# A change to a kernel

A Trainium2 kernel in raw Bass. Each change is traced through the code before it is run; then its result is given, and at the end why.

## The inputs

From the reference program:

~~~python
kernel_name = 'mk_decoder_postln_d4_seqx_r4_60b82e'
~~~

The reference program's inputs, by name, type and shape:

~~~text
x: float32 [8, 100, 256]
ctx_1024: float32 [8, 361, 256]
mask_SxS_bc0: bool [100, 100]
mask_Bx1xSxS2_ik0: int32 [8, 1, 100, 361]
L0_attn_Wq: float32 [256, 256]
L0_attn_Wk: float32 [256, 256]
L0_attn_Wv: float32 [256, 256]
L0_attn_Wo: float32 [256, 256]
L0_xattn_Wq: float32 [256, 256]
L0_xattn_bq: float32 [256]
L0_xattn_Wk: float32 [256, 256]
L0_xattn_bk: float32 [256]
L0_xattn_Wv: float32 [256, 256]
L0_xattn_bv: float32 [256]
L0_xattn_Wp: float32 [256, 256]
L0_xattn_bp: float32 [256]
L0_ffn_weight: float32 [256, 256]
L0_ffn_ln_gamma: float32 [256]
L0_ffn_ln_beta: float32 [256]
L1_attn_w_in: float32 [1024, 256]
L1_attn_w_conv: float32 [512, 1, 4]
L1_attn_w_xproj: float32 [96, 512]
L1_attn_w_dt: float32 [512, 64]
L1_attn_b_dt: float32 [512]
L1_attn_A_log: float32 [512, 16]
L1_attn_D: float32 [512]
L1_attn_w_out: float32 [256, 512]
L1_xattn_Wq: float32 [256, 1024]
L1_xattn_bq: float32 [1024]
L1_xattn_Wk: float32 [256, 1024]
L1_xattn_bk: float32 [1024]
L1_xattn_Wv: float32 [256, 1024]
L1_xattn_bv: float32 [1024]
L1_xattn_Wo: float32 [1024, 256]
L1_xattn_bo: float32 [256]
L1_ffn_wq: float32 [256, 256]
L1_ffn_wk: float32 [256, 256]
L1_ffn_wv: float32 [256, 256]
L1_ffn_wp: float32 [256, 256]
L1_ffn_wo: float32 [256, 256]
L1_ffn_ln1_g: float32 [256]
L1_ffn_ln1_b: float32 [256]
L1_ffn_ln2_g: float32 [256]
L1_ffn_ln2_b: float32 [256]
L1_ffn_sel_w: float32 [256, 32]
L1_ffn_keys: float32 [32, 256, 128]
L1_ffn_values: float32 [32, 128, 256]
L2_attn_norm_w: float32 [256]
L2_attn_Wq: float32 [256, 256]
L2_attn_Wk: float32 [256, 256]
L2_attn_Wv: float32 [256, 256]
L2_attn_Wbeta: float32 [8, 256]
L2_attn_bbeta: float32 [8]
L2_attn_Wig: float32 [8, 256]
L2_attn_big: float32 [8]
L2_attn_Wog: float32 [8, 256]
L2_attn_bog: float32 [8]
L2_attn_Wout: float32 [256, 256]
L2_attn_bout: float32 [256]
L2_xattn_Wq: float32 [256, 256]
L2_xattn_Wk: float32 [256, 256]
L2_xattn_Wv: float32 [256, 256]
L2_xattn_hist_W: float32 [256, 512]
L2_xattn_hist_b: float32 [512]
L2_xattn_hist_ln_g: float32 [512]
L2_xattn_hist_ln_b: float32 [512]
L2_xattn_ctx_W1: float32 [512, 128]
L2_xattn_ctx_b1: float32 [128]
L2_xattn_ctx_W2: float32 [128, 1]
L2_xattn_ctx_b2: float32 [1]
L2_xattn_kg_W1: float32 [512, 256]
L2_xattn_kg_b1: float32 [256]
L2_xattn_kg_ln_g: float32 [256]
L2_xattn_kg_ln_b: float32 [256]
L2_xattn_kg_W2: float32 [256, 144]
L2_xattn_kg_b2: float32 [144]
L2_xattn_proj_W: float32 [256, 256]
L2_xattn_proj_b: float32 [256]
L2_ffn_gate_w: float32 [15, 256]
L2_ffn_fc1_w: float32 [15, 512, 256]
L2_ffn_fc1_b: float32 [15, 512]
L2_ffn_geglu_mult: float32 [15, 256]
L2_ffn_fc2_w: float32 [15, 256, 256]
L2_ffn_fc2_b: float32 [15, 256]
L2_ffn_s_fc1_w: float32 [1024, 256]
L2_ffn_s_fc1_b: float32 [1024]
L2_ffn_s_geglu_mult: float32 [512]
L2_ffn_s_fc2_w: float32 [256, 512]
L2_ffn_s_fc2_b: float32 [256]
L3_attn_wqk: float32 [256, 256]
L3_attn_wov: float32 [256, 256]
L3_xattn_W_q: float32 [256, 256]
L3_xattn_W_k: float32 [256, 256]
L3_xattn_W_v: float32 [256, 256]
L3_xattn_W_o: float32 [256, 256]
L3_ffn_g_shared: float32 [256]
L3_ffn_W1_s: float32 [2, 256, 1024]
L3_ffn_b1_s: float32 [2, 1024]
L3_ffn_W2_s: float32 [2, 1024, 256]
L3_ffn_b2_s: float32 [2, 256]
L3_ffn_g_routed: float32 [256]
L3_ffn_W1_r: float32 [8, 256, 1024]
L3_ffn_b1_r: float32 [8, 1024]
L3_ffn_W2_r: float32 [8, 1024, 256]
L3_ffn_b2_r: float32 [8, 256]
L3_ffn_centroids: float32 [256, 8]
~~~

## The kernel

This version passes the check below. Parts that the changes do not touch are left out, as marked.

~~~python
from collections import namedtuple
from contextlib import ExitStack, contextmanager
import numpy as np
import concourse.bass as bass
import concourse.mybir as mybir
F32 = mybir.dt.float32
F32R = mybir.dt.float32r
I32 = mybir.dt.int32
U8 = mybir.dt.uint8
ALU = mybir.AluOpType
ACT = mybir.ActivationFunctionType
AX = mybir.AxisListType
B, S, D = 8, 100, 256
KEYS = 361
P = 128
KT = D // P
TOK = B * S
KROWS = 121
# ... lines 19 to 21 left out
TURN = 4
# ... lines 23 to 54 left out
def stage_sems(nc, names, looped=False):
# ... lines 56 to 71 left out
def norm_sum_vector(dve, st, s, y, x_b, bias, j=0):
# ... lines 73 to 80 left out
def norm_stats_vector(dve, st, s, j=0):
# ... lines 82 to 84 left out
def normalise_vector(dve, st, s, j=0, gain=None, shift=None):
# ... lines 86 to 96 left out
def rstd_pool(pool, st, s, j=0, eps=1e-5):
# ... lines 98 to 101 left out
def store_pool(pool, st, s, x_b, j=0):
    pool.wait_ge(s.xnew_ready, j + 1)
    pool.tensor_copy(x_b, st.xnew[:, j, :]).then_inc(s.x_stored, 1)
def turn_tensor(pe, st, s, bank, j=0):
    pe.wait_ge(s.xnew_ready, j + 1)
    for k in range(KT):
        last = pe.transpose(st.ps[:, bank, k * S:(k + 1) * S], st.xnew[:, j, k * P:(k + 1) * P], st.ident[0:S, 0:S])
    last.then_inc(s.xnew_turned, 1)
def store_scalar(act, st, s, bank, xt_b, j=0):
    act.wait_ge(s.xnew_turned, j + 1)
    act.activation(xt_b, st.ps[:, bank, 0:KT * S].rearrange("p (k t) -> p k t", k=KT), ACT.Copy)
def all_batches(nc, ctx, st, name):
    def sb(n, shape):
        return ctx.enter_context(nc.sbuf_tensor(f"{name}_{n}", shape, F32))
    wide = State()
    wide.ps, wide.ident, wide.minus_half, wide.xnew = st.ps, st.ident, st.minus_half, st.X
    wide.resid = sb("all_resid", [S, B, D])
# ... lines 119 to 128 left out
def attention(nc, st, name, heads, hd, cross, w, bias=None, plus_one=False, mask=None, mask_dram=None,
# ... lines 130 to 138 left out
    groups = heads // pg
# ... lines 140 to 144 left out
    bias = bias or {}
# ... lines 146 to 173 left out
    through = [x for n in sorted(table) for x in table[n] if x[0] not in ("o", "norm")]
    place = {x: c for c, x in enumerate(through)}
    side_bank = lambda x: 6 + place[x] % 2
    with ExitStack() as ctx:
        def sb(n, shape, dt=F32):
            return ctx.enter_context(nc.sbuf_tensor(f"{name}_{n}", shape, dt))
        norm = st if per_turn == TURN else all_batches(nc, ctx, st, f"{name}_heads")
        if norm is not st:
            norm.xnew = sb("xnew", [S, B, D])
# ... lines 183 to 206 left out
            def _(pool):
                pool.memset(probs[:], 0.0).then_inc(s.buffers_cleared, 1)
                pool.memset(vals[:], 0.0).then_inc(s.buffers_cleared, 1)
                if conv:
                    pool.memset(sm[:], 0.0).then_inc(s.buffers_cleared, 1)
                pool.wait_ge(s.buffers_cleared, 3 if conv else 2)
# ... lines 213 to 216 left out
        with turns_of(nc, B // per_turn) as turn, stage_sems(nc, sems + NORM_SEMS, looped=B > per_turn) as s, nc.Block(no_gpsimd_drain=True) as block:
# ... lines 218 to 324 left out
            def _(pe):
                def issue(x):
# ... lines 327 to 344 left out
                    elif kind == "v":
                        t, col = part
                        rows = min(krows, nk - t * krows)
# ... lines 348 to 437 left out
            def _(act):
                def copy_out(x):
# ... lines 440 to 455 left out
                    elif kind == "v":
                        t, col = part
                        rows = min(krows, nk - t * krows)
# ... lines 459 to 496 left out
            def _(dve):
                def copy_out(x):
# ... lines 499 to 508 left out
                    elif kind == "v":
                        t, col = part
                        rows = min(krows, nk - t * krows)
                        dve.tensor_tensor(vals[0:rows, j % nv, t, col:col + vw], st.ps[0:rows, bank, 0:vw], bias["v"][0:rows, col:col + vw],
                                          ALU.add).then_inc(copied, 1)
                    else:
                        resid = norm.resid[:, j, :]
# ... lines 516 to 541 left out
                def maxima(n):
# ... lines 543 to 547 left out
                    rows = score_tile(n)
                    if masked:
# ... lines 550 to 564 left out
                        rows = s_sb[:, n % 2]
# ... lines 566 to 602 left out
def quad_attention(nc, st, name, w, bias=None, plus_one=False, rope=None, mask_dram=None):
    H, HD = 16, 16
    quads = B * QUADS
    T = 3
    rows = [min(KROWS, KEYS - t * KROWS) for t in range(T)]
    S_BANK, T_BANK, O_BANK, SIDE = 0, 4, 6, 7
    HALF = B // 2
    with ExitStack() as ctx:
        def sb(n, shape, dt=F32):
            return ctx.enter_context(nc.sbuf_tensor(f"{name}_{n}", shape, dt))
# ... lines 613 to 633 left out
        with stage_sems(nc, sems + NORM_SEMS) as s, nc.Block(no_gpsimd_drain=True) as block:
# ... lines 635 to 695 left out
                def _(sp):
                    for j in range(B):
                        if j >= 2:
                            sp.wait_ge(s.mask_ready, j - 1)
                        sp.dma_start(mask_i[:, j % 2, :], mask_dram[j]).then_inc((s.mask_loaded0, s.mask_loaded1)[j % 2], 16)
# ... lines 701 to 732 left out
            def _(pe):
                def project(x):
# ... lines 735 to 1020 left out
def self_heads(nc, st, name, w, bias=None, mask=None, conv=None, xT=None, inner=None, between=None):
    H, HD = 16, 16
    G = PER_QUAD
    T_BANK, O_BANK, SIDE = 4, 6, 7
    HALF = B // 2
    AHEAD, STAGED = 3, 3
    LOADED = B - 1
    xT = st.XT if xT is None else xT
    with ExitStack() as ctx:
        def sb(n, shape, dt=F32):
            return ctx.enter_context(nc.sbuf_tensor(f"{name}_{n}", shape, dt))
# ... lines 1032 to 1053 left out
        with stage_sems(nc, sems + NORM_SEMS) as s, nc.Block(no_gpsimd_drain=True) as block:
# ... lines 1055 to 1119 left out
                def _(sp):
                    for j in range(B):
                        if j >= 2:
                            sp.wait_ge(s.conv_ready, G * (j - 1))
                        sp.dma_start(taps[:, j % 2, :], conv.windows(j)).then_inc((s.taps_loaded0, s.taps_loaded1)[j % 2], 16)
# ... lines 1125 to 1144 left out
            def _(pe):
                def project(kind, j, part):
# ... lines 1147 to 1500 left out
def wide_heads(nc, st, name, w, bias):
    H, HD, PAIRS, T = 16, 64, 8, 3
    rows = [min(KROWS, KEYS - t * KROWS) for t in range(T)]
# ... lines 1504 to 1524 left out
    with ExitStack() as ctx:
        def sb(n, shape, dt=F32):
            return ctx.enter_context(nc.sbuf_tensor(f"{name}_{n}", shape, dt))
# ... lines 1528 to 1551 left out
            def _(sp):
                for p in range(pairs):
                    if p >= K_RING:
                        sp.wait_ge(s.scores_ready, p - K_RING + 1)
                    sp.dma_start(kT[:, p % K_RING, :], st.keys64[p]).then_inc(k_loaded[p % K_RING], 16)
# ... lines 1557 to 1793 left out
def l0_ffn(nc, st, dram):
    QB, EPS, LN_EPS = 128.0, 1e-5, 1e-3
    ROUND = 12582912.0
    wt = st.w["f2w"]
    with ExitStack() as ctx:
        def sb(n, shape, dt=F32):
            return ctx.enter_context(nc.sbuf_tensor(f"l0f_{n}", shape, dt))
# ... lines 1801 to 1820 left out
            def _(pe):
                pe.wait_ge(s.ones_set, 1)
                pe.wait_ge(s.wabs_ready, 1)
                pe.matmul(st.ps[:, 0, 0:1], ones[:], wabs[:], start=True, stop=True).then_inc(s.wsum_ready, 1)
# ... lines 1825 to 1864 left out
        with stage_sems(nc, ["xq_turned", "xqT_ready"] + NORM_SEMS) as s, nc.Block(no_gpsimd_drain=True) as block:
            @block.gpsimd
            def _(pool):
                for j in range(B):
                    rstd_pool(pool, wide, s, j)
# ... lines 1870 to 1883 left out
            def _(act):
                for j in range(B):
                    act.wait_ge(s.xq_turned, j + 1)
                    act.activation(xqT[:, j], st.ps[:, j, 0:KT * S].rearrange("p (k t) -> p k t", k=KT), ACT.Copy).then_inc(s.xqT_ready, 1)
                for j in range(B):
                    store_scalar(act, wide, s, j, st.XT[:, :, j, :], j)
            @block.vector
            def _(dve):
                def add(j):
                    dve.wait_ge(s.y_ready, j + 1)
                    dve.scalar_tensor_tensor(wide.resid[:, j, :], st.ps[0:S, j, 0:D], gmax[:, 3:4], st.X[:, j, :],
# ... lines 1895 to 1898 left out
def l1_attn(nc, st, dram):
    DIN, NS, R, TAPS = 512, 16, 64, 4
    M = DIN // P
    HALF = TOK // 2
    pad = TAPS - 1
    w_in = st.w["m_in"].rearrange("p (k n) -> p k n", k=KT)
    w_xp = st.w["m_xproj"].rearrange("p (k n) -> p k n", k=M)
    w_out = st.w["m_out"].rearrange("p (k n) -> p k n", k=M)
    w_conv = st.w["m_conv"].rearrange("p (m j) -> p m j", m=M)
    a_log = st.w["m_alog"].rearrange("p (m n) -> p m n", m=M)
    XTf = st.XT[:].rearrange("p k b t -> p k (b t)")
    with ExitStack() as ctx:
        def sb(n, shape, dt=F32):
            return ctx.enter_context(nc.sbuf_tensor(f"l1a_{n}", shape, dt))
        hs = sb("hs", [P, M, TOK])
# ... lines 1914 to 1993 stand in the diff
                        dve.wait_ge(s.hs_raw, m + 1)
                        acc = hs[:, m, :].rearrange("p (b t) -> p b t", t=S)
                        dve.tensor_scalar(acc, hpad[:, m, :, 0:S], w_conv[:, m, 0:1], None, ALU.mult).then_inc(s.conv_step, 1)
                        for j in range(1, TAPS):
# ... lines 1998 to 2011 stand in the diff
                        dve.wait_ge(s.log_done, m + 1)
# ... lines 2013 to 2024 stand in the diff
            KEY_TILES, KEYS_AHEAD, STAGED, KEY_LAG = 8 * B, 6, 3, 5
            key_sb = sb2("key_sb", [P, STAGED, KEYS])
            w_key = st.w["a4k"].rearrange("p (k n) -> p k n", k=KT)
            key_bank = lambda u: st.ps[:, 2 + u % 2, 0:KEYS]
            dx = sb2("dx", [P, 4, HALF])
            per_pair = 2 * NS
            steps = 2 * M * NS
            groups = steps // 2
            FINISH_LAG = 3
            y_bank = lambda m: st.ps[:, m % 2, 0:HALF]
            key_halves = lambda n: 2 * KEYS_AHEAD + n * 2 * (KEY_TILES - KEYS_AHEAD) // steps
            keys_copied = lambda n: KEYS_AHEAD if n <= KEY_LAG else key_halves(n - KEY_LAG) // 2
            da = lambda n: st.ps[:, 4 + n % 2, 0:HALF]
            on_pool = lambda n: n % 3 == 2
            pool_before = lambda n: n // 3
# ... lines 2040 to 2046 stand in the diff
                key_stored = [s.key_stored0, s.key_stored1, s.key_stored2]
                def step(n):
                    pair, rest = divmod(n, per_pair)
# ... lines 2050 to 2076 stand in the diff
                        sp.wait_ge(key_stored[r], 16 * len(range(r, KEY_TILES, STAGED)))
                @block.gpsimd
                def _(pool):
                    def times_c(n):
                        g = n // 2
                        pool.wait_ge(s.scan_done, n + 1)
                        if n >= DONE:
                            pool.wait_ge(s.sum_done, n - DONE + 1)
                        pool.tensor_tensor(zc[:, n % DONE, :], z(n), rows[:, g % RING, 1, :], ALU.mult).then_inc(s.zc_pool, 1)
                    for n in range(steps):
                        j, i, m, g = step(n)
                        if i == 0:
                            pool.tensor_tensor(dx[:, m, :], delta_h[:, m, j, :], hs_h[:, m, j, :], ALU.mult).then_inc(s.dx_ready, 1)
                            pool.wait_ge(s.dx_ready, j * M + m + 1)
                        if m % 2 == 0:
                            wait_rows(pool, g)
                        if n >= BUFS:
                            pool.wait_ge(s.scan_done, n - BUFS + 1)
                        pool.tensor_tensor(dbx[:, n % BUFS, :], dx[:, m, :], rows[:, g % RING, 0, :], ALU.mult).then_inc(s.dbx_ready, 1)
# ... lines 2096 to 2101 left out
                def _(act):
                    def copy_key(u):
# ... lines 2104 to 2108 left out
                        act.activation(key_sb[:, u % STAGED, :], key_bank(u), ACT.Identity, bias=st.w["a4bk"][:, u % 8:u % 8 + 1]).then_inc(s.key_copied, 1)
                    for n in range(steps):
                        j, i, m, g = step(n)
                        if n >= 2:
                            act.wait_ge(s.scan_done, n - 1)
                        act.activation(da(n), delta_h[:, m, j, :], ACT.Exp, scale=a_log[:, m, i:i + 1]).then_inc(s.da_ready, 1)
                        act.wait_ge(s.da_ready, n + 1)
                        act.mul(st.ps[:, 4 + n % 2, 0:HALF:S], st.ps[:, 4 + n % 2, 0:HALF:S], 0.0).then_inc(s.da_reset, 1)
                        if n == 1:
                            for u in range(KEYS_AHEAD):
                                copy_key(u)
                        for u in range(keys_copied(n), keys_copied(n + 1)):
                            copy_key(u)
                    for u in range(keys_copied(steps), KEY_TILES):
                        copy_key(u)
                @block.vector
                def _(dve):
                    def times_c(n):
                        j, i, m, g = step(n)
                        wait_rows(dve, g)
                        dve.wait_ge(s.scan_done, n + 1)
                        if n >= DONE:
                            dve.wait_ge(s.sum_done, n - DONE + 1)
                        dve.tensor_tensor(zc[:, n % DONE, :], z(n), rows[:, g % RING, 1, :], ALU.mult).then_inc(s.zc_dve, 1)
                    def finish(j, m):
# ... lines 2134 to 2137 left out
                        dve.wait_ge(s.skip_done, j * M + m + 1)
                        dve.tensor_tensor(tile, hs_h[:, m, j, :], tile, ALU.mult).then_inc(s.tile_done, 1)
                    for n in range(steps):
                        dve.wait_ge(s.da_reset, n + 1)
                        dve.wait_ge(s.dbx_ready, n + 1)
# ... lines 2143 to 2145 left out
                        elif dve_before(n) >= 2:
                            dve.wait_ge(s.zc_dve, dve_before(n) - 1)
                        dve.tensor_tensor_scan(z(n), da(n), dbx[:, n % BUFS, :], 0.0, ALU.mult, ALU.add).then_inc(s.scan_done, 1)
# ... lines 2149 to 2158 left out
                def _(pe):
# ... lines 2160 to 2170 left out
                    for n in range(steps):
                        j, i, m, g = step(n)
                        pe.wait_ge(*((s.zc_pool, pool_before(n) + 1) if on_pool(n) else (s.zc_dve, dve_before(n) + 1)))
                        if i == 0 and n >= per_pair:
                            pe.wait_ge(s.skip_done, j * M + m - 1)
# ... lines 2176 to 2179 left out
        with stage_sems(nc, NORM_SEMS) as s, nc.Block(no_gpsimd_drain=True) as block:
            @block.gpsimd
            def _(pool):
                for j in range(B):
                    rstd_pool(pool, wide, s, j)
            @block.tensor
            def _(pe):
                for j in range(B):
                    for k in range(M):
                        last = pe.matmul(st.ps[0:S, j, 0:D], gate[:, k, j * S:(j + 1) * S], w_out[:, k, :], start=(k == 0), stop=(k == M - 1))
                    last.then_inc(s.y_ready, 1)
                for j in range(B):
                    turn_tensor(pe, wide, s, j, j)
            @block.scalar
            def _(act):
                for j in range(B):
                    store_scalar(act, wide, s, j, st.XT[:, :, j, :], j)
            @block.vector
            def _(dve):
                all_norms_vector(dve, wide, s, lambda j: norm_sum_vector(dve, wide, s, st.ps[0:S, j, 0:D], st.X[:, j, :], None, j))
GATE_SEMS = ["logits_ready", "score_ready", "score_step", "top_ready", "picked_ready", "left_ready", "gate_step",
             "gate_ready", "gate_turned", "gateT_stored", "first_loaded"]
class Gate:
    def __init__(self, nc, ctx, name, experts, top, ones_in_front, ones_behind, turns_per_gate=1):
        def sb(n, shape):
            return ctx.enter_context(nc.sbuf_tensor(f"{name}_{n}", shape, F32))
# ... lines 2206 to 2211 left out
        self.gate = sb("gate", [S, B, self.width])
# ... lines 2213 to 2256 left out
def experts(nc, st, name, kind, units, weights_in, gate, gate_row, inputs, b2, routed=None):
    HALF = TOK // 2
# ... lines 2259 to 2266 left out
    with ExitStack() as ctx:
        def sb(n, shape, dt=F32):
            return ctx.enter_context(nc.sbuf_tensor(f"{name}_{n}", shape, dt))
# ... lines 2270 to 2281 left out
        with stage_sems(nc, sems) as s, nc.Block(no_gpsimd_drain=True) as block:
# ... lines 2283 to 2333 left out
                def _(pool):
                    routed.pool_scatter(pool)
            if len(inputs) > 1:
                @block.gpsimd
                def _(pool):
                    for n, (_, x) in enumerate(inputs[1:], 1):
                        pool.wait_ge(s.x_cut, n + 1)
                        pool.wait_ge(s.x_split, n)
                        pool.tensor_tensor(x_low[n][:].bitcast(F32R), x, x_high[n][:], ALU.subtract).then_inc(s.x_split, 1)
# ... lines 2343 to 2470 left out
def experts_tail(nc, st, name, out=None):
# ... lines 2472 to 2474 left out
        with stage_sems(nc, NORM_SEMS) as s, nc.Block(no_gpsimd_drain=True) as block:
            @block.gpsimd
            def _(pool):
                for j in range(B):
                    rstd_pool(pool, wide, s, j)
# ... lines 2480 to 2490 left out
                def _(act):
                    for j in range(B):
                        store_scalar(act, wide, s, j, st.XT[:, :, j, :], j)
            else:
                @block.sync
                def _(sp):
                    for j in range(B):
                        sp.wait_ge(s.xnew_ready, j + 1)
                        sp.dma_start(out[j], wide.xnew[:, j, :]).then_inc(st.x_out, 16)
                    sp.wait_ge(st.x_out, 16 * B)
            @block.vector
            def _(dve):
                all_norms_vector(dve, wide, s, lambda j: norm_sum_vector(dve, wide, s, st.ps[0:S, j, 0:D], st.X[:, j, :], None, j))
# ... lines 2504 to 2506 left out
class Routes:
    SLOTS = 4
    def __init__(self, nc, ctx, st, name, experts, top, units, first_unit, unit_cols, constants, spare):
        def sb(n, shape, dt=F32):
            return ctx.enter_context(nc.sbuf_tensor(f"{name}_{n}", shape, dt))
# ... lines 2512 to 2518 left out
        self.before, self.ones = sb("before", [S, S]), sb("ones", [S, S])
# ... lines 2520 to 2531 left out
        self.rows = nc.dram_tensor(f"{name}_rows", (self.tiles * P, D), F32).ap()
# ... lines 2533 to 2546 left out
    def tensor_rank(self, pe, st, s):
        C = self.counts(st)
# ... lines 2549 to 2560 left out
    def vector_route(self, dve, st, s, gate):
        E, C, K, N = self.experts, self.counts(st), self.top, self.tiles
# ... lines 2563 to 2615 left out
def routed_experts(nc, st, routes, gain):
    N, R = routes.tiles, routes.SLOTS
# ... lines 2618 to 2621 left out
    with ExitStack() as ctx:
        def sb(n, shape, dt=F32):
            return ctx.enter_context(nc.sbuf_tensor(f"{name}_routed_{n}", shape, dt))
# ... lines 2625 to 2632 left out
        with stage_sems(nc, sems) as s, nc.Block(no_gpsimd_drain=True) as block:
            rows_loaded = [s.rows_loaded0, s.rows_loaded1, s.rows_loaded2, s.rows_loaded3, s.rows_loaded4, s.rows_loaded5]
# ... lines 2635 to 2766 left out
            def _(pool):
                for u in range(U):
                    pool.wait_ge(s.w2_cut, u + 1)
                    pool.tensor_tensor(r(w_low[u % 2][:, :, off2:offb]), landing[u % R][:, :, off2:offb], w_high[u % 2][:, :, off2:offb],
                                       ALU.subtract).then_inc(s.w2_split, 1)
                pool.wait_ge(s.w2_split, U)
def routed_tail(nc, st, routes, out=None):
# ... lines 2774 to 2802 left out
                def _(act):
                    for j in range(B):
                        store_scalar(act, wide, s, j, st.XT[:, :, j, :], j)
            else:
                @block.sync
                def _(sp):
                    for j in range(B):
                        sp.wait_ge(s.xnew_ready, j + 1)
                        sp.dma_start(out[j], wide.xnew[:, j, :]).then_inc(st.x_out, 16)
                    sp.wait_ge(st.x_out, 16 * B)
# ... lines 2813 to 2829 left out
def l2_ffn(nc, st, dram):
    E, TOP, EPS = 15, 3, 1e-20
    with ExitStack() as ctx:
        sb = lambda n, shape: ctx.enter_context(nc.sbuf_tensor(f"l2f_{n}", shape, F32))
        st.yT = sb("yT", [P, KT, TOK])
        raw, expsum, rexpsum = sb("raw", [S, B, E]), sb("expsum", [S, B]), sb("rexpsum", [S, B])
        gate = Gate(nc, ctx, "l2f", E, TOP, 0, 2)
# ... lines 2837 to 2839 left out
            def _(sp):
                landing.sync_first(sp, s)
            @block.gpsimd
            def _(pool):
                gate.pool_marks(pool, s)
            @block.tensor
            def _(pe):
                gate.tensor_logits(pe, st, s, st.XT, st.w["f8gate"].rearrange("p (k e) -> p k e", k=KT))
                gate.tensor_turn(pe, st, s)
            @block.scalar
            def _(act):
                act.wait_ge(s.score_step, 2)
                act.activation(raw[:], raw[:], ACT.Exp).then_inc(s.exp_done, 1)
                gate.scalar_store(act, st, s)
# ... lines 2854 to 2879 left out
def l3_ffn(nc, st, dram):
    E, TOP, EPS = 8, 2, float(np.finfo(np.float32).eps)
    with ExitStack() as ctx:
        sb = lambda n, shape: ctx.enter_context(nc.sbuf_tensor(f"l3f_{n}", shape, F32))
        st.yT = sb("yT", [P, KT, TOK])
        xs = sb("xs", [P, KT, B, S])
        gate = Gate(nc, ctx, "l3f", E, TOP, 2, 0, turns_per_gate=2)
# ... lines 2887 to 2889 left out
        with ExitStack() as ctx2:
            sb2 = lambda n, shape: ctx2.enter_context(nc.sbuf_tensor(f"l3f_{n}", shape, F32))
# ... lines 2892 to 2896 left out
                def _(sp):
                    landing.sync_first(sp, s)
                    routes.sync_clear(sp, s)
                @block.gpsimd
                def _(pool):
                    gate.pool_marks(pool, s)
                    routes.pool_constants(pool, st, s)
                    pool.wait_ge(s.sq_ready, B)
                    pool.tensor_scalar(ms[:], ss[:], 1.0 / D, EPS, ALU.mult, ALU.add).then_inc(s.ms_ready, 1)
                    pool.wait_ge(s.ms_ready, 1)
                    pool.tensor_tensor(rrms[:], ms[:], st.minus_half[0:S, :].to_broadcast([S, B]), ALU.pow).then_inc(s.rms_ready, 1)
# ... lines 2908 to 2953 left out
def l1_ffn(nc, st, dram):
    E, TOP, H = 32, 4, 16
# ... lines 2956 to 2959 left out
    with ExitStack() as ctx:
        sb = lambda n, shape: ctx.enter_context(nc.sbuf_tensor(f"l1f_{n}", shape, F32))
        x2T = sb("xT", [P, KT, B, S])
        with ExitStack() as ctx2:
            sb2 = lambda n, shape: ctx2.enter_context(nc.sbuf_tensor(f"l1f_{n}", shape, F32))
            pT = sb2("pT", [P, KT, REL])
            with ExitStack() as ctx4:
                wide = all_batches(nc, ctx4, st, "l1f_first")
                wide.resid, wide.xnew = st.X, wide.resid
                with stage_sems(nc, NORM_SEMS + ["p_ready", "p_done", "x1_stored"]) as s, nc.Block(no_gpsimd_drain=True) as block:
                    tile = lambda j: st.ps[:, j, 0:KT * S].rearrange("p (k t) -> p k t", k=KT)
                    @block.gpsimd
                    def _(pool):
                        for j in range(B):
                            rstd_pool(pool, wide, s, j)
                    @block.vector
                    def _(dve):
                        for j in range(B + NORM_LAG):
                            if j < B:
                                norm_stats_vector(dve, wide, s, j)
                            if j >= NORM_LAG:
                                normalise_vector(dve, wide, s, j - NORM_LAG, st.w["f5g1"][0:S, :], st.w["f5s1"][0:S, :])
# ... lines 2982 to 2991 left out
                    def _(act):
                        act.wait_ge(s.p_ready, 1)
                        act.activation(pT[:], st.ps[:, 0:KT, 0:REL], ACT.Copy).then_inc(s.p_done, 1)
                        for j in range(B):
                            act.wait_ge(s.xnew_turned, j + 1)
                            act.activation(x2T[:, :, j, :], tile(j), ACT.Copy).then_inc(s.x1_stored, 1)
# ... lines 2998 to 3001 left out
            self_heads(nc, st, "l1f", weights(st, "f5"), xT=x2T, inner=InnerNorm(st.w["f5g2"][0:S, :], st.w["f5s2"][0:S, :], x2T),
                       between=Between(pT=pT, rows=position_rows, skewed=skewed))
        st.yT = sb("yT", [P, KT, TOK])
        gate = Gate(nc, ctx, "l1f", E, TOP, 0, 0)
        landing = Landing(nc, ctx, "l1f", KT * 2 * P + 2 * D, dram["l1_ffn_units"])
        with stage_sems(nc, GATE_SEMS + ["marks_set"]) as s, nc.Block(no_gpsimd_drain=True) as block:
            @block.sync
            def _(sp):
                landing.sync_first(sp, s)
            @block.gpsimd
            def _(pool):
                gate.pool_marks(pool, s)
            @block.tensor
            def _(pe):
                gate.tensor_logits(pe, st, s, x2T, st.w["f5sel"].rearrange("p (k e) -> p k e", k=KT))
                gate.tensor_turn(pe, st, s)
            @block.scalar
            def _(act):
                act.wait_ge(s.logits_ready, 1)
                act.wait_ge(s.marks_set, 1)
                act.activation(gate.scores[:, :, 0:E], gate.logits(st), ACT.Sigmoid).then_inc(s.score_ready, 1)
                gate.scalar_store(act, st, s)
            @block.vector
            def _(dve):
                out, scores, left = gate.vector_pick(dve, s)
                dve.tensor_tensor(out, scores, left, ALU.subtract).then_inc(s.gate_ready, 1)
# ... lines 3028 to 3030 left out
def l2_attn(nc, st, dram):
    H, HD, EPS = 8, 32, 1e-6
    HPT = P // HD
    view = lambda n: st.w[n].rearrange("p (k n) -> p k n", k=KT)
    wq, wk, wrq, wrk = view("a6q"), view("a6k"), view("a6rq"), view("a6rk")
    wvg, wout = view("a6vg"), view("a6o")
    VG = D + 3 * H
    norm_w, gate_bias = st.w["a6norm"][0:S, :], st.w["a6bgates"][0:S, :]
    cos, sin = st.w["a6cos"], st.w["a6sin"]
    js = range(TURN)
    with ExitStack() as ctx:
# ... lines 3042 to 3047 stand in the diff
        beta_pad = sb("beta_pad", [P, TURN, S])
        entries, decay = sb("entries", [S, TURN, H, S]), sb("decay", [S, TURN, H, S])
        o_sb, oT = sb("o_sb", [S, TURN, D]), sb("oT", [P, TURN, KT, S])
        with stage_sems(nc, ["first_zero"]) as s, nc.Block(no_gpsimd_drain=True) as block:
            @block.gpsimd
            def _(pool):
                pool.memset(beta_pad[:], 0.0).then_inc(s.first_zero, 1)
# ... lines 3055 to 3057 left out
        with nc.Fori(0, B // TURN) as turn, stage_sems(nc, sems + NORM_SEMS, looped=True) as s, nc.Block() as block:
            x_b = lambda j: st.X[:, turn * TURN + j, :]
# ... lines 3060 to 3077 left out
            def _(pe):
                for j in js:
                    pe.wait_ge(s.h_ready, j + 1)
                    for k in range(KT):
                        last = pe.transpose(st.ps[:, 2 * j, k * S:(k + 1) * S], st.xnew[:, j, k * P:(k + 1) * P], st.ident[0:S, 0:S])
# ... lines 3083 to 3088 left out
                for turned in range(2):
                    for i in range(2 * KT):
# ... lines 3091 to 3093 left out
                        for k in range(KT):
                            last = pe.matmul(st.ps[:, 2 * i + 1 - turned, 0:TURN * S], w[:, k, m * P:(m + 1) * P], hT[:, :, k, :],
# ... lines 3096 to 3109 left out
                for first in range(0, TURN, 2):
# ... lines 3111 to 3137 left out
            def _(act):
# ... lines 3139 to 3141 left out
                for j in js:
                    act.wait_ge(s.qk_ready, j + 1)
                    act.activation(qk[:, j], tiles(2 * j + 1, TURN), ACT.Copy).then_inc(s.qk_done, 1)
# ... lines 3145 to 3193 left out
def l2_xattn(nc, st, dram):
    H, C, TAPS, NT, EPS = 16, 512, 9, 3, 1e-5
# ... lines 3196 to 3203 left out
    with ExitStack() as ctx:
        sb = lambda n, shape, dt=F32: ctx.enter_context(nc.sbuf_tensor(f"l2x_{n}", shape, dt))
        keep, mask_add = sb("keep", [S, S]), sb("mask_add", [S, S])
        with ExitStack() as ctx2:
            sb2 = lambda n, shape: ctx2.enter_context(nc.sbuf_tensor(f"l2x_{n}", shape, F32))
# ... lines 3209 to 3217 left out
            hb, hg, hs = st.w["a7hb"], st.w["a7hg"], st.w["a7hs"]
# ... lines 3219 to 3223 left out
            with stage_sems(nc, sems) as s, nc.Block(no_gpsimd_drain=True) as block:
                buf = lambda n: eh[:, n % KEPT]
                @block.sync
                def _(sp):
                    sp.wait_ge(s.zeros_set, 1)
                    sp.dma_start(scratch.rearrange("b l -> (b l)").rearrange("(p n) -> p n", p=ZERO_ROWS), zeros[:]).then_inc(s.zeros_stored, 16)
                    sp.wait_ge(s.zeros_stored, 16)
# ... lines 3231 to 3255 left out
                def _(pe):
                    def project(n):
# ... lines 3258 to 3415 left out
                def _(sp):
                    sp.dma_start(net_rows[:], dram["kernel_net_rows"]).then_inc(s.rows_loaded, 16)
                    sp.dma_start(m_u8[:], dram["self_mask"]).then_inc(s.mask_loaded, 16)
                    sp.wait_ge(s.kern8_done, 1)
                    sp.dma_start(tap_rows, kern8[:].rearrange("b h (c r) -> b (h c) r", r=3)).then_inc(s.taps_stored, 16)
                    sp.wait_ge(s.taps_stored, 16)
                @block.gpsimd
                def _(pool):
                    pool.wait_ge(s.kp_step, 3)
                    pool.tensor_scalar(kvar[:], kmv[:, 1:2], EPS, None, ALU.add).then_inc(s.kvar_done, 1)
                    pool.wait_ge(s.kvar_done, 1)
                    pool.tensor_tensor(krstd[:], kvar[:], st.minus_half[0:B, :], ALU.pow).then_inc(s.krstd_done, 1)
# ... lines 3428 to 3521 left out
def rows_on_partitions(*parts):
    rows = np.concatenate(parts)
# ... lines 3524 to 3532 left out
    sw, sb, sm = a["L2_ffn_s_fc1_w"], a["L2_ffn_s_fc1_b"], a["L2_ffn_s_geglu_mult"]
# ... lines 3534 to 3551 left out
def pack_plan():
    T = lambda n: (lambda a: k_major(a[n].T))
    N = lambda n: (lambda a: k_major(a[n]))
# ... lines 3555 to 3564 left out
    plan[3] = [("m_in", 2048, T("L1_attn_w_in")), ("m_conv", 16, lambda a: a["L1_attn_w_conv"].reshape(4, P, 4).transpose(1, 0, 2).reshape(P, 16)),
               ("m_xproj", 384, T("L1_attn_w_xproj")),
               ("m_dt", 512, lambda a: np.concatenate([a["L1_attn_w_dt"].T, np.zeros((64, 512), np.float32)])),
               ("m_bdt", 4, col("L1_attn_b_dt")),
# ... lines 3569 to 3615 left out
def program(nc, dram, out, stages):
    plan = pack_plan()
    st = State()
    with ExitStack() as ctx:
        def sb(n, shape, dt=F32):
            return ctx.enter_context(nc.sbuf_tensor(n, shape, dt))
        st.X = sb("X", [S, B, D])
# ... lines 3623 to 3629 stand in the diff
        st.tables = sb("tables_sb", [P, sum(n for _, n in TABLES)])
        ends = np.cumsum([n for _, n in TABLES])
        st.ident, st.causal, st.causal_high, heads16, heads64, st.quarter16, st.minus_quarter16 = (st.tables[:, int(end) - n:int(end)] for (_, n), end in zip(TABLES, ends))
        st.head_mask = {16: heads16, 64: heads64}
        st.w = {}
        size = [max([sum(n for _, n, _ in plan[i]) for i in stages if i % 2 == r] + [1]) for r in range(2)]
        region = [sb(f"weights{r}", [P, size[r]]) for r in range(2)]
# ... lines 3637 to 3648 left out
        st.routing = [ctx.enter_context(nc.semaphore(f"routing{i}")) for i in range(4 + Routes.SLOTS)]
        st.x_out, st.out = ctx.enter_context(nc.semaphore("x_out")), out
        st.pack_loaded = pack_loaded
        st.keys64 = nc.dram_tensor("l1x_keys", (8 * B, P, KEYS), F32).ap()
        SETS.append(SemaphoreSets(nc))
        with nc.Block(no_gpsimd_drain=True) as block:
            @block.sync
            def _(sp):
                sp.dma_start(packs[stages[0]], dram[f"pack{stages[0]}"]).then_inc(pack_loaded[stages[0]], 16)
                sp.dma_start(st.XT[:], dram["x_features"]).then_inc(start_loaded, 16)
                sp.dma_start(st.tables[:], dram["tables"]).then_inc(start_loaded, 16)
                sp.dma_start(st.X[:], dram["x_tokens"]).then_inc(x_loaded, 16)
                sp.wait_ge(start_loaded, 32)
            @block.gpsimd
            def _(pool):
                pool.memset(st.minus_half[:], -0.5).then_inc(half_set, 1)
        for n, i in enumerate(stages):
# ... lines 3666 to 3670 left out
            for eng in (nc.tensor, nc.vector, nc.scalar, nc.gpsimd):
                eng.wait_ge(pack_loaded[i], 16)
                if n == min(1, len(stages) - 1):
                    eng.wait_ge(ctx_loaded, 16)
                if n == 0:
                    eng.wait_ge(half_set, 1)
                if n == 0 and eng is nc.vector:
                    eng.wait_ge(x_loaded, 16)
# ... lines 3679 to 3690 left out
    bias = {n: st.w["a1b" + n] for n in "qkvo"}
    quad_attention(nc, st, "l0x", weights(st, "a1"), bias=bias, plus_one=True)
def l1_xattn(nc, st, dram):
    bias = scaled_query_bias(nc, st, "a4", 0.125)
# ... lines 3695 to 3699 left out
def scaled_query_bias(nc, st, prefix, scale):
    bq = st.w[prefix + "bq"]
    with stage_sems(nc, ["bias_scaled"]) as s, nc.Block(no_gpsimd_drain=True) as block:
        @block.vector
        def _(dve):
            dve.tensor_scalar(bq, bq, scale, None, ALU.mult).then_inc(s.bias_scaled, 1)
# ... lines 3706 to 3709 left out
def build(nc, arrays, stages=range(12)):
    dram = {n: nc.dram_tensor(n, v.shape, mybir.dt.from_np(v.dtype), kind="ExternalInput").ap() for n, v in arrays.items()}
# ... lines 3712 to 3720 left out
~~~

## The check

Each version is built for the chip and then run in the instruction-level simulator with its race detector on. The run must end, and the outputs must be finite and agree with the reference within bounds. A version can fail by a data race, a semaphore race, a deadlock, NaN or inf, wrong values, a read of memory that it has not written, or a refusal by the build. The simulator fills memory that was never written with NaN and refuses most reads of bytes that still belong to an earlier tile.

## Change 1, to the kernel above

~~~diff
--- before.py
+++ after.py
@@ -1914,80 +1914,123 @@
         gate = sb("gate", [P, M, TOK])
         xdbl = sb("xdbl", [R + 2 * NS, TOK])
         delta = sb("delta", [P, M, TOK])
+        RING = 6
+        rows = sb("rows", [P, RING, 2, HALF])
+        rows_dram = nc.dram_tensor("l1a_rows_spilled", (2, NS, 2, HALF), F32).ap()
+        row_group = lambda g: rows_dram[g // (2 * NS), g % NS].partition_broadcast(P)
         with ExitStack() as ctx2:
             def sb2(n, shape, dt=F32):
                 return ctx2.enter_context(nc.sbuf_tensor(f"l1a_{n}", shape, dt))
             hpad = sb2("hpad", [P, M, B, pad + S])
-            vraw, ev, lg = (sb2(n, [P, M, TOK]) for n in ("vraw", "ev", "lg"))
+            vraw, ev = (sb2(n, [P, M, TOK]) for n in ("vraw", "ev"))
+            lg = hpad[:].rearrange("p m b t -> p m (b t)")[:, :, 0:TOK]
             er = sb2("er", [P, M, TOK])
             with stage_sems(nc, ["hpad_zero", "proj_ready", "hs_raw", "gate_done", "conv_step", "hs_done", "xdbl_ready",
-                                 "xdbl_done", "dt_ready", "v_done", "abs_done", "exp_done", "log_done", "sp_step",
-                                 "delta_done", "a_done", "a_negative"]) as s, nc.Block(no_gpsimd_drain=True) as block:
+                                 "xdbl_done", "dt_ready", "v_done", "v_shifted", "abs_done", "exp_done", "log_done", "sp_step",
+                                 "delta_done", "a_done", "a_negative", "rows_stored", "rows_loaded"]) as s, nc.Block(no_gpsimd_drain=True) as block:
                 @block.gpsimd
                 def _(pool):
                     pool.memset(hpad[:], 0.0).then_inc(s.hpad_zero, 1)
                     pool.wait_ge(s.a_done, 1)
                     pool.tensor_scalar(st.w["m_alog"], st.w["m_alog"], -1.0, None, ALU.mult).then_inc(s.a_negative, 1)
                     pool.wait_ge(s.a_negative, 1)
+                @block.sync
+                def _(sp):
+                    sp.wait_ge(s.xdbl_done, 1)
+                    for c in range(2):
+                        sp.dma_start(rows_dram[:, :, c, :].rearrange("j i t -> i j t"),
+                                     xdbl[R + c * NS:R + (c + 1) * NS, :].rearrange("i (j t) -> i j t", j=2)).then_inc(s.rows_stored, 16)
+                    sp.wait_ge(s.rows_stored, 32)
+                    for g in range(RING):
+                        sp.dma_start(rows[:, g], row_group(g)).then_inc(s.rows_loaded, 16)
+                    sp.wait_ge(s.rows_loaded, 16 * RING)
+                BEFORE_DT = 2
+                gate_bank = lambda m: (0, 2, 6, 0)[m]
+                dt_bank = lambda m: (6, 0, 2, 4)[m]
+                XPROJ_BANK = 4
+                pair_of_banks = lambda b: st.ps[:, b:b + 2, 0:HALF]
+                by_bank = lambda t: t.rearrange("p (j t) -> p j t", j=2)
+                shifted_by_scalar = lambda m: m < 2
                 @block.tensor
                 def _(pe):
-                    for m in range(2 * M):
-                        if m >= 4:
-                            pe.wait_ge(s.hs_raw, m - 3)
+                    def project(m, bank):
                         for j in range(2):
                             for k in range(KT):
-                                last = pe.matmul(st.ps[:, 2 * (m % 4) + j, 0:HALF], w_in[:, k, m * P:(m + 1) * P],
+                                last = pe.matmul(st.ps[:, bank + j, 0:HALF], w_in[:, k, m * P:(m + 1) * P],
                                                  XTf[:, k, j * HALF:(j + 1) * HALF], start=(k == 0), stop=(k == KT - 1))
                         last.then_inc(s.proj_ready, 1)
-                    pe.wait_ge(s.hs_raw, M)
-                    pe.wait_ge(s.gate_done, 1)
-                    pe.wait_ge(s.hs_done, M)
-                    for j in range(2):
-                        for k in range(M):
-                            last = pe.matmul(st.ps[0:R + 2 * NS, j, 0:HALF], w_xp[:, k, :], hs[:, k, j * HALF:(j + 1) * HALF],
+                    def project_gate(m):
+                        if m < BEFORE_DT:
+                            pe.wait_ge(s.hs_raw, m + 1)
+                        else:
+                            pe.wait_ge(s.abs_done, m - 1)
+                            pe.wait_ge(s.v_done, m - 1)
+                        project(M + m, gate_bank(m))
+                    def project_x(k):
+                        pe.wait_ge(s.hs_done, k + 1)
+                        if k == 0:
+                            pe.wait_ge(s.hs_raw, 3)
+                        for j in range(2):
+                            last = pe.matmul(st.ps[0:R + 2 * NS, XPROJ_BANK + j, 0:HALF], w_xp[:, k, :], hs[:, k, j * HALF:(j + 1) * HALF],
                                              start=(k == 0), stop=(k == M - 1))
-                    last.then_inc(s.xdbl_ready, 1)
+                        if k == M - 1:
+                            last.then_inc(s.xdbl_ready, 1)
+                    for m in range(M):
+                        project(m, 2 * m)
+                    project_gate(0)
+                    project_x(0)
+                    project_gate(1)
+                    for k in range(1, M):
+                        project_x(k)
                     pe.wait_ge(s.xdbl_done, 1)
                     for m in range(M):
-                        if m >= 2:
-                            pe.wait_ge(s.v_done, m - 1)
-                        else:
-                            pe.wait_ge(s.gate_done, M)
+                        if m == 0:
+                            pe.wait_ge(s.hs_raw, M)
+                        elif m < 3:
+                            pe.wait_ge(s.gate_done, m)
                         for j in range(2):
-                            last = pe.matmul(st.ps[:, 4 + 2 * (m % 2) + j, 0:HALF], st.w["m_dt"][0:R + 2 * NS, m * P:(m + 1) * P],
+                            last = pe.matmul(st.ps[:, dt_bank(m) + j, 0:HALF], st.w["m_dt"][0:R + 2 * NS, m * P:(m + 1) * P],
                                              xdbl[:, j * HALF:(j + 1) * HALF], start=True, stop=True)
                         last.then_inc(s.dt_ready, 1)
+                    for m in range(BEFORE_DT, M):
+                        project_gate(m)
                 @block.scalar
                 def _(act):
+                    def silu_gate(m):
+                        act.wait_ge(s.proj_ready, M + m + 1)
+                        act.activation(by_bank(gate[:, m, :]), pair_of_banks(gate_bank(m)), ACT.Silu).then_inc(s.gate_done, 1)
+                    def silu_features(m):
+                        act.wait_ge(s.conv_step, TAPS * (m + 1))
+                        act.activation(hs[:, m, :], hs[:, m, :], ACT.Silu).then_inc(s.hs_done, 1)
                     act.wait_ge(s.hpad_zero, 1)
-                    for m in range(2 * M):
+                    for m in range(M):
                         act.wait_ge(s.proj_ready, m + 1)
                         for j in range(2):
-                            ps = st.ps[:, 2 * (m % 4) + j, 0:HALF]
-                            if m < M:
-                                last = act.activation(hpad[:, m, j * B // 2:(j + 1) * B // 2, pad:],
-                                                      ps.rearrange("p (b t) -> p b t", t=S), ACT.Copy)
-                            else:
-                                last = act.activation(gate[:, m - M, j * HALF:(j + 1) * HALF], ps, ACT.Silu)
-                        last.then_inc(s.hs_raw if m < M else s.gate_done, 1)
-                    for m in range(M):
-                        act.wait_ge(s.conv_step, TAPS * (m + 1))
-                        act.activation(hs[:, m, :], hs[:, m, :], ACT.Silu).then_inc(s.hs_done, 1)
+                            last = act.activation(hpad[:, m, j * B // 2:(j + 1) * B // 2, pad:],
+                                                  st.ps[:, 2 * m + j, 0:HALF].rearrange("p (b t) -> p b t", t=S), ACT.Copy)
+                        last.then_inc(s.hs_raw, 1)
+                    silu_features(0)
+                    silu_features(1)
+                    silu_gate(0)
+                    silu_features(2)
+                    silu_gate(1)
+                    silu_features(3)
                     act.wait_ge(s.xdbl_ready, 1)
-                    act.activation(xdbl[:].rearrange("p (j t) -> p j t", j=2), st.ps[0:R + 2 * NS, 0:2, 0:HALF], ACT.Copy).then_inc(s.xdbl_done, 1)
+                    act.activation(by_bank(xdbl[:]), st.ps[0:R + 2 * NS, XPROJ_BANK:XPROJ_BANK + 2, 0:HALF], ACT.Copy).then_inc(s.xdbl_done, 1)
                     act.activation(st.w["m_alog"], st.w["m_alog"], ACT.Exp).then_inc(s.a_done, 1)
                     for m in range(M):
                         act.wait_ge(s.dt_ready, m + 1)
-                        ps = st.ps[:, 4 + 2 * (m % 2):6 + 2 * (m % 2), 0:HALF]
-                        by_bank = lambda t: t[:, m, :].rearrange("p (j t) -> p j t", j=2)
-                        act.activation(by_bank(ev), ps, ACT.Abs, bias=st.w["m_bdt"][:, m:m + 1]).then_inc(s.abs_done, 1)
-                        act.activation(by_bank(vraw), ps, ACT.Identity, bias=st.w["m_bdt"][:, m:m + 1]).then_inc(s.v_done, 1)
-                    for m in range(M):
+                        ps = pair_of_banks(dt_bank(m))
+                        act.activation(by_bank(ev[:, m, :]), ps, ACT.Abs, bias=st.w["m_bdt"][:, m:m + 1]).then_inc(s.abs_done, 1)
+                        if shifted_by_scalar(m):
+                            act.activation(by_bank(vraw[:, m, :]), ps, ACT.Identity, bias=st.w["m_bdt"][:, m:m + 1]).then_inc(s.v_done, 1)
                         act.wait_ge(s.abs_done, m + 1)
                         act.activation(ev[:, m, :], ev[:, m, :], ACT.Exp, scale=-1.0).then_inc(s.exp_done, 1)
                     for m in range(M):
                         act.wait_ge(s.exp_done, m + 1)
                         act.activation(lg[:, m, :], ev[:, m, :], ACT.Ln, bias=1.0).then_inc(s.log_done, 1)
+                    for m in range(BEFORE_DT, M):
+                        silu_gate(m)
                 @block.vector
                 def _(dve):
                     for m in range(M):
@@ -1998,14 +2041,23 @@
                             dve.wait_ge(s.conv_step, TAPS * m + j)
                             dve.scalar_tensor_tensor(acc, hpad[:, m, :, j:j + S], w_conv[:, m, j:j + 1], acc,
                                                      ALU.mult, ALU.add).then_inc(s.conv_step, 1)
+                    def shift(m):
+                        dve.wait_ge(s.dt_ready, m + 1)
+                        dve.tensor_scalar(by_bank(vraw[:, m, :]), pair_of_banks(dt_bank(m)), st.w["m_bdt"][:, m:m + 1], 0.0,
+                                          ALU.add, ALU.max).then_inc(s.v_shifted, 1)
                     for m in range(M):
                         rest = er[:, m, :]
+                        if m + 1 < M and not shifted_by_scalar(m + 1):
+                            shift(m + 1)
                         dve.wait_ge(s.exp_done, m + 1)
                         dve.tensor_scalar(rest, ev[:, m, :], 1.0, 1.0, ALU.add, ALU.subtract).then_inc(s.sp_step, 1)
                         dve.wait_ge(s.sp_step, 3 * m + 1)
                         dve.tensor_tensor(rest, ev[:, m, :], rest, ALU.subtract).then_inc(s.sp_step, 1)
                         dve.wait_ge(s.sp_step, 3 * m + 2)
-                        dve.wait_ge(s.v_done, m + 1)
+                        if shifted_by_scalar(m):
+                            dve.wait_ge(s.v_done, m + 1)
+                        else:
+                            dve.wait_ge(s.v_shifted, m - 1)
                         dve.scalar_tensor_tensor(rest, vraw[:, m, :], 0.0, rest, ALU.max, ALU.add).then_inc(s.sp_step, 1)
                     for m in range(M):
                         dve.wait_ge(s.sp_step, 3 * m + 3)
@@ -2013,12 +2065,10 @@
                         dve.tensor_tensor(delta[:, m, :], lg[:, m, :], er[:, m, :], ALU.add).then_inc(s.delta_done, 1)
         halves = lambda t: t[:].rearrange("p m (j t) -> p m j t", j=2)
         hs_h, gate_h, delta_h = halves(hs), halves(gate), halves(delta)
-        rows_dram = nc.dram_tensor("l1a_rows_spilled", (2, NS, 2, HALF), F32).ap()
         with ExitStack() as ctx2:
             def sb2(n, shape):
                 return ctx2.enter_context(nc.sbuf_tensor(f"l1a_{n}", shape, F32))
-            BUFS, RING = 4, 6
-            rows = sb2("rows", [P, RING, 2, HALF])
+            BUFS = 4
             DONE = 8
             dbx, zc = sb2("dbx", [P, BUFS, HALF]), sb2("zc", [P, DONE, HALF])
             z_pool = sb2("z_pool", [P, 2, HALF])
@@ -2040,7 +2090,7 @@
             dve_before = lambda n: n - pool_before(n)
             z = lambda n: z_pool[:, pool_before(n) % 2, :] if on_pool(n) else st.ps[:, 6 + dve_before(n) % 2, 0:HALF]
             row_sems = [f"rows_loaded{r}" for r in range(RING)]
-            with stage_sems(nc, ["rows_stored", "dx_ready", "da_ready", "da_reset", "dbx_ready", "scan_done",
+            with stage_sems(nc, ["dx_ready", "da_ready", "da_reset", "dbx_ready", "scan_done",
                                  "zc_dve", "zc_pool", "sum_done", "skip_done", "tile_done", "key_ready", "key_copied",
                                  "key_stored0", "key_stored1", "key_stored2"] + row_sems) as s, nc.Block(no_gpsimd_drain=True) as block:
                 rows_loaded = [s.rows_loaded0, s.rows_loaded1, s.rows_loaded2, s.rows_loaded3, s.rows_loaded4, s.rows_loaded5]
@@ -2050,27 +2100,22 @@
                     i, part = divmod(rest, 2)
                     return pair // 2, i, pair % 2 * 2 + part, n // 2
                 def wait_rows(eng, g):
-                    eng.wait_ge(rows_loaded[g % RING], 16 * (g // RING + 1))
+                    if g >= RING:
+                        eng.wait_ge(rows_loaded[g % RING], 16 * (g // RING))
                 @block.sync
                 def _(sp):
-                    for c in range(2):
-                        sp.dma_start(rows_dram[:, :, c, :].rearrange("j i t -> i j t"),
-                                     xdbl[R + c * NS:R + (c + 1) * NS, :].rearrange("i (j t) -> i j t", j=2)).then_inc(s.rows_stored, 16)
                     def store_key(u):
                         sp.wait_ge(s.key_copied, u + 1)
                         sp.dma_start(st.keys64[u], key_sb[:, u % STAGED, :]).then_inc(key_stored[u % STAGED], 16)
-                    sp.wait_ge(s.rows_stored, 32)
-                    for g in range(groups):
-                        if g >= RING:
-                            sp.wait_ge(s.zc_dve, dve_before((g - RING + 1) * 2))
+                    for u in range(KEYS_AHEAD):
+                        store_key(u)
+                    for g in range(RING, groups):
+                        sp.wait_ge(s.zc_dve, dve_before((g - RING + 1) * 2))
+                        if g > RING:
                             sp.wait_ge(s.zc_pool, pool_before((g - RING + 1) * 2))
-                        sp.dma_start(rows[:, g % RING], rows_dram[g // (2 * NS), g % NS].partition_broadcast(P)).then_inc(rows_loaded[g % RING], 16)
-                        if g == RING - 1:
-                            for u in range(KEYS_AHEAD):
-                                store_key(u)
-                        if g >= RING:
-                            for u in range(keys_copied(2 * (g - RING)), keys_copied(2 * (g - RING + 1))):
-                                store_key(u)
+                        sp.dma_start(rows[:, g % RING], row_group(g)).then_inc(rows_loaded[g % RING], 16)
+                        for u in range(keys_copied(2 * (g - RING)), keys_copied(2 * (g - RING + 1))):
+                            store_key(u)
                     for u in range(keys_copied(2 * (groups - RING)), KEY_TILES):
                         store_key(u)
                     for r in range(STAGED):
@@ -3042,6 +3087,7 @@
         def sb(n, shape):
             return ctx.enter_context(nc.sbuf_tensor(f"l2a_{n}", shape, F32))
         ss, ms = sb("ss", [S, TURN]), sb("ms", [S, TURN])
+        st.resid, st.xnew = sb("resid", [S, TURN, D]), sb("xnew", [S, TURN, D])
         hT = sb("hT", [P, TURN, KT, S])
         qk, rqk = sb("qk", [P, 2 * KT, TURN, S]), sb("rqk", [P, 2 * KT, TURN, S])
         vg = sb("vg", [S, TURN, VG])
@@ -3623,7 +3669,6 @@
         st.XT = sb("XT", [P, KT, B, S])
         st.ctxT = sb("ctxT", [P, B, KT, KEYS])
         st.ps = ctx.enter_context(nc.psum_tensor("ps", [P, 8, BANK], F32))
-        st.resid, st.xnew = sb("resid", [S, TURN, D]), sb("xnew", [S, TURN, D])
         st.stats, st.meanvar = sb("stats", [S, TURN, 6]), sb("meanvar", [S, TURN, 2])
         st.vareps, st.rstd = sb("vareps", [S, TURN]), sb("rstd", [S, TURN])
         st.minus_half = sb("minus_half", [P, 1])
~~~

### Trace

1. The hunks in order.
   - `rows`, `RING` and `rows_dram` move to the outer scope, and `lg` becomes a view of `hpad`.
   - The first block gains the semaphores `v_shifted`, `rows_stored` and `rows_loaded`, and a sync stream that spills `xdbl` and loads six groups.
   - The tensor stream is reordered over banks given by `gate_bank`, `dt_bank` and `XPROJ_BANK`.
   - The scalar stream is reordered, and `vraw` for m = 2, 3 moves to the vector engine through `shift`.
   - In the second block `wait_rows` and the sync loop skip the first six groups, and `rows_stored` goes.
   - `st.resid` and `st.xnew` move from `program` to `l2_attn`.

2. Space. `rows` takes 6·2·400·4 = 19200 bytes per partition, now also live in the first block. `lg` gave back 4·800·4 = 12800, and `st.resid` plus `st.xnew` gave back 2·4·256·4 = 8192. The first block therefore shrinks by 1792 bytes. The scan block shrinks by 8192, and `l2_attn` is unchanged. The last norm block gains 11008 net, but the large `ctx2` buffers are gone by then. Nothing grows at a peak that can be seen.

3. Does `lg` overwrite `hpad` while the convolution still reads it? Row m of `hpad` is 8·103 = 824 elements, and `lg` takes the first 800 of the same row. The first Ln is on the scalar queue after `silu_features(3)`, which waits `conv_step` ≥ 16, the last convolution step. The memset and the scalar copies into `hpad` precede those reads through `hpad_zero` and `hs_raw`. This view is ordered.

4. Projections. `project(m, 2 * m)` fills banks 0 to 7.
   - Gate 0 goes to banks 0, 1 after `hs_raw` ≥ 1.
   - `project_x(0)` goes to banks 4, 5 after `hs_raw` ≥ 3, which covers the copy of m = 2.
   - Gate 1 goes to banks 2, 3 after `hs_raw` ≥ 2.
   - `project_x(1..3)` adds into 4, 5. The interleaved gate 1 starts in other banks, so its start flag clears no bits of banks 4, 5; the Trainium skill's PSUM page bounds that clear to the output's bank.

5. Is there a cycle between tensor and scalar? The scalar engine issues features 0, features 1, gate 0, features 2, gate 1, features 3. Gate 0 needs `proj_ready` = 5, available before `project_x(0)`. Gate 1 needs 6, which comes after `project_x(0)`, and that needs only `hs_done` 1. `project_x(3)` needs `hs_done` 4, posted without any tensor result beyond gate 1. No cycle forms.

6. The dt banks against their former users.
   - m = 0 takes banks 6, 7 after `hs_raw` ≥ 4.
   - m = 1 takes 0, 1 after `gate_done` ≥ 1.
   - m = 2 takes 2, 3 after `gate_done` ≥ 2.
   - m = 3 takes 4, 5, whose reader posted `xdbl_done`.
   - Gate 2 reuses 6, 7 after `abs_done` ≥ 1 and `v_done` ≥ 1, both readers of dt 0.
   - Gate 3 reuses 0, 1 after values 2 and 2.

   `v_done` ends at 2, and no wait asks for more. Every tensor write is ordered against its earlier readers.

7. The vector side of m = 2, 3. `shift(2)` runs at loop trip 1 and `shift(3)` at trip 2. `v_shifted` is awaited at m − 1, giving 1 and 2. The clamp at zero is repeated later by `ALU.max`, so the values agree. The operands are a PSUM tensor input and a `[P, 1]` scalar into SBUF, which is legal.

8. Who else touches banks 2, 3 during `shift(2)`? The scalar engine runs `act.wait_ge(s.dt_ready, m + 1)` with m = 2, then `ACT.Abs` over `pair_of_banks(dt_bank(2))`. The vector engine runs `dve.wait_ge(s.dt_ready, 3)` and then reads the same two banks, all 128 partitions. Is there another wait between them? Before `shift(2)` the vector queue has waited only on trip 0's `exp_done` 1, its `sp_step` values and `v_done` 1. The scalar engine waits on no vector semaphore there; its last was `conv_step` 16. Nothing orders the pair in either direction. The same holds for banks 4, 5 with Abs(3) and `shift(3)` after `dt_ready` ≥ 4.

9. Are two reads harmless? For ordinary memory they would be. For PSUM, the Trainium skill's PSUM page states that scalar and vector accesses to one bank and quadrant at once are a collision, reads against reads included. The old lines kept both readers of each dt bank on the scalar queue, so this exposure is new. Whether the simulator applies the rule to two reads is not visible in the code.

10. Spill and preload. The sync engine waits `xdbl_done`, posts two stores of 16 each, waits for 32, issues six loads and waits for 96. Full totals are awaited, so shared counting hides nothing. `rows` has no other user in that block.

11. The scan block. Groups 0 to 5 need no wait. Group 6 reloads slot 0 after `zc_dve` ≥ `dve_before(2)` = 2, and n = 0, 1 both run on the vector engine. Their products follow the scans, which follow the pool's reads for `dbx`. Group 7 waits `dve_before(4)` = 3 and `pool_before(4)` = 1, covering n = 2 and 3. Readers of group 6 wait 16·(6//6) = 16, the slot's first increment in this block. The last group, 63, waits `dve_before(116)` = 78 and `pool_before(116)` = 38. `store_key` for the first six now precedes group 6, as it did before.

12. `st.resid` and `st.xnew`: `l2_attn` allocates both before its printed uses. `attention` takes `norm = st` only if `per_turn == TURN`; its callers are left out, so this stays undecided.

13. Ranking. Semaphore counts, bank reuse, the `lg` view and the row ring all close. The one place left open is step 8: Abs and `shift` read one bank pair from two engines with only the common `dt_ready` before them. It would be met in the first `l1_attn` block, as a PSUM bank conflict. The forecast is that failure. The doubt is that both accesses are reads, which a detector watching only for writes would let through.

Verdict before the run: it fails with a data race (chance of passing: 49 in 100).

### Result

The version failed with a data race.

~~~text
PsumBankConflict: PSUM bank conflict (core 0): DVE READ(ps) and the earlier Activation READ(ps) both use PSUM bank 2, partitions 0-31, and nothing orders them: the earlier instruction is Activation instruction #431 and engine DVE is only synchronized with Activation instructions through #427.
Prior Instruction I-4547 : ACT Activation wait:S[dt_ready]>=3 out=[dt.float32@l1a_ev_set+1600:[[3200, 128], [1, 800]]] in=[dt.float32@ps_set+1024:[[4096, 128], [512, 2], [1, 400]], dt.float32@weights1_set+2962:[[5167, 128], [1, 1]], 1, 0] func=ActivationFunctionType.Abs  update:S[abs_done]++1
Current Instruction I-4608 : DVE TensorScalarPtr wait:S[dt_ready]>=3 out=[dt.float32@l1a_vraw_set+1600:[[3200, 128], [1, 800]]] in=[dt.float32@ps_set+1024:[[4096, 128], [512, 2], [1, 400]], dt.float32@weights1_set+2962:[[5167, 128], [1, 1]], 0] op0=AluOpType.add reverse0=False op1=AluOpType.max reverse1=False apply_transpose=False is_tensor_scalar_addr=False is_scalar_tensor_tensor=False is_tensor_tensor_scan=False negate_second_output=False  update:S[v_shifted]++1
~~~

## Trying a fix

Step 8 found this. The message's Activation #431 is its Abs(2) (I-4547), the DVE TensorScalarPtr I-4608 its `shift(2)`; both wait `dt_ready` ≥ 3 and read bank 2. `shift` must wait for `abs_done` m + 1, which also covers m = 3 on banks 4, 5.

~~~diff
--- before.py
+++ after.py
@@ -2044,4 +2044,5 @@
                     def shift(m):
                         dve.wait_ge(s.dt_ready, m + 1)
+                        dve.wait_ge(s.abs_done, m + 1)
                         dve.tensor_scalar(by_bank(vraw[:, m, :]), pair_of_banks(dt_bank(m)), st.w["m_bdt"][:, m:m + 1], 0.0,
                                           ALU.add, ALU.max).then_inc(s.v_shifted, 1)
~~~

`abs_done` 3 and 4 are posted by Abs(2) and Abs(3) themselves, so each shift starts after the other reader of its bank pair. The scalar loop waits for no vector semaphore before these, so no cycle forms, and later gates use banks 6, 7 and 0, 1. No count or space changes. The remaining risk is a later fault in the moved row loads or left-out lines that this stop hid. Chance of passing: 88 in 100.

The patched version passed the check.

The pass confirms that `abs_done` m + 1 orders both shifts, m = 2 and 3, and cures the fault; the patched version was not run on a chip. The kept `dt_ready` wait is redundant, since Abs waits for it too. Given up is the overlap of Abs and `shift`, and `shift(2)` in trip 1 now holds that trip's own work until Abs(2) is done.

## Why change 1 failed

The deciding rule is in the Trainium skill's PSUM page: two engines must not use one bank and quadrant at once, reads included. Before the change one in-order scalar queue kept the two readers of a dt bank apart. The page reports error 1004 and mostly wrong data for colliding readers, so a chip is harmed when the reads overlap.

The trace in hindsight. Step 8 decided it. Its "has waited only on trip 0's" values is false: the vector queue had also waited `hs_raw` up to 4 and `conv_step`, all earlier than Abs, so the gap stands.

Step 5's "needs only `hs_done` 1" is false: `project_x(0)` also waits `hs_raw` 3, as step 4 says. The scalar queue posts that before its gates, so no cycle follows.

Step 13's "The one place left open is step 8" is false: step 12 stayed undecided, resting on left-out callers. The patched version keeps that `st.resid` move and passes.

Step 1's "move to the outer scope" is false for `rows_dram`: it already stood in the outer `with`, and only moved ahead of the first block.

Step 9's doubt is settled: the detector does apply the rule to two reads.

To carry over. When one of two readers of the same PSUM bank and quadrant moves to another engine, check for a wait between the two reads themselves. A common wait on the matmul that filled the bank orders neither after the other, and reads against reads count as a conflict.
